# A change to a kernel

A Trainium2 kernel in raw Bass. Each change is traced through the code before it is run; then its result is given, and at the end why.

## The inputs

From the reference program:

~~~python
kernel_name = 'mk_perceiver_d1_seqx_r8_d314b1'
~~~

The reference program's inputs, by name, type and shape:

~~~text
x: float32 [16, 32, 512]
ctx_4096: float32 [16, 512, 512]
L0_xattn_x1_scale: float32 [1]
L0_xattn_x1_zp: float32 [1]
L0_xattn_x2_scale: float32 [1]
L0_xattn_x2_zp: float32 [1]
L0_attn_wq: float32 [512, 512]
L0_attn_bq: float32 [512]
L0_attn_wk: float32 [512, 512]
L0_attn_bk: float32 [512]
L0_attn_wv: float32 [512, 512]
L0_attn_bv: float32 [512]
L0_attn_wl: float32 [512, 512]
L0_attn_bl: float32 [512]
L0_ffn_A_w: float32 [512, 512]
L0_ffn_B_w: float32 [512, 512]
L0_ffn_Wq_w: float32 [16, 512]
L0_ffn_keys: float32 [64, 16]
~~~

## The kernel

This version passes the check below. Parts that the changes do not touch are left out, as marked.

~~~python
from contextlib import ExitStack
import concourse.bass as bass
from concourse import mybir
ALU = mybir.AluOpType
ACT = mybir.ActivationFunctionType
AX_X = mybir.AxisListType.X
F32 = mybir.dt.float32
BF16 = mybir.dt.bfloat16
U8 = mybir.dt.uint8
P = 128
Q = 32
LN_EPS = 1e-5
CENTER = 128.0
NEG = -3.0e38
S = Q // 2
SCALING = 2.0
# ... lines 17 to 19 left out
def view(ap, offset, dims):
    return bass.AP(ap.tensor, ap.offset + offset, [ap.ap[0]] + dims)
def build(nc, x, ctx, quant_in, biases_in, wqT, wkT, wvT, aT, bT, wrT, keysT, out):
    NB, L, D = x.shape
    TILES = NB * L // P
    BPT = P // L
    KC = D // P
    E, RD = keysT.shape[1], keysT.shape[0]
    RANK = aT.shape[1] // E
    H = 32
    HD = D // H
    HALF = KC // 2 * D
    LW = L + 1
    RS = 2 * BPT * LW
    assert L == Q and H == Q and HD == 16 and ctx.shape == (NB, D, D)
    with ExitStack() as stack:
# ... lines 36 to 42 left out
        sem_x_rest_in = sem("x_rest_in")
        sem_scalars_in = sem("scalars_in")
        sem_biases_in = sem("biases_in")
        sem_bias_row = sem("bias_row")
        sem_bias_spread = sem("bias_spread")
        sem_ones_row = sem("ones_row")
# ... lines 49 to 66 left out
        sem_ln1_stats = sem("ln1_stats")
        sem_ln1_mean = sem("ln1_mean")
# ... lines 69 to 74 left out
        sem_q1T_ready = sem("q1T_ready")
# ... lines 76 to 84 left out
        sem_ln2_mean = sem("ln2_mean")
        sem_ln2_eps = sem("ln2_eps")
        sem_ln2_rstd = sem("ln2_rstd")
        sem_h2_ready = sem("h2_ready")
        sem_h2_transposed = sem("h2_transposed")
        sem_h2T_ready = sem("h2T_ready")
# ... lines 91 to 93 left out
        sem_q_biased = sem("q_biased")
        sem_ctx_bf_pool = sem("ctx_bf_pool")
        sem_k_biased = sem("k_biased")
        sem_v_biased = sem("v_biased")
        sem_qT_ready = sem("qT_ready")
        sem_kT_ready = sem("kT_ready")
# ... lines 100 to 117 left out
        sem_h3T_ready = sem("h3T_ready")
# ... lines 119 to 128 left out
        sem_gate_ready = sem("gate_ready")
        sem_gate_sum = sem("gate_sum")
        sem_gate_recip = sem("gate_recip")
        sem_z_done = sem("z_done")
        sem_z_gated = sem("z_gated")
        sem_zg_transposed = sem("zg_transposed")
        sem_zgT_ready = sem("zgT_ready")
        sem_out_done = sem("out_done")
        sem_y_ready = sem("y_ready")
# ... lines 138 to 141 left out
        wq, wk, wv, wa, wb = (sb(n, [P, KC, D]) for n in ("wq", "wk", "wv", "wa", "wb"))
        wr = sb("wr", [P, KC, RD])
        keys = sb("keys", [RD, E])
        biases = sb("biases", [P, 3, D])
        bias_row = sb("bias_row", [1, 3 * D])
        ones_row = sb("ones_row", [1, P])
        ident = sb("ident", [P, P])
# ... lines 149 to 156 left out
        x_sb = sb("x_sb", [P, TILES, D])
# ... lines 158 to 163 left out
        cbf = sb("cbf", [P, BF_SLOTS, KC, D], BF16)
# ... lines 165 to 172 left out
        h2 = sb("h2", [P, D])
        h2T = sb("h2T", [P, KC, P])
        q_sb, k_sb = (sb(n, [P, D + HD]) for n in ("q_sb", "k_sb"))
        v_sb = sb("v_sb", [P, D])
        qT, kT, eT = (sb(n, [P, Q, H]) for n in ("qT", "kT", "eT"))
# ... lines 178 to 182 left out
        attn = sb("attn", [P, D])
        h3 = sb("h3", [P, D])
        h3T = sb("h3T", [P, KC, P])
        router_qT = sb("router_qT", [RD, P])
        r_scores = sb("r_scores", [P, 2, E])
        r_rest = sb("r_rest", [P, E])
        r_top = sb("r_top", [P, 2, 8])
        r_negmax = sb("r_negmax", [P, 1])
        r_exp = sb("r_exp", [P, 2, E])
        gate = sb("gate", [P, E])
        gate_sum = sb("gate_sum", [P, 1])
        gate_recip = sb("gate_recip", [P, 1])
        zg = sb("zg", [P, D])
        zgT = sb("zgT", [P, KC, P])
        q1 = sb("q1", [P, 2, D], BF16)
        h1 = sb("h1", [P, 2, D])
        ps1 = ps("ps1", [P, 2, 512])
        ps_att = ps("ps_att", [P, Q, H])
        ps_a = ps("ps_a", [P, D])
        ps_b = ps("ps_b", [P, D])
# ... lines 203 to 208 stand in the diff
        chunked = lambda w: w.rearrange("(c p) n -> p c n", p=P)
        vector_centres = (2, 3)
        def centred(n):
            by_vector = sum(m <= n for m in vector_centres)
            return (sem_ctx_bf, by_vector) if n in vector_centres else (sem_ctx_bf_pool, n + 1 - by_vector)
        def product_bank(step, tile):
            return (ps_a, ps_b)[(5 * tile + step) % 2]
        block = stack.enter_context(nc.Block())
        @block.sync
        def _(sp):
# ... lines 219 to 226 left out
            def load_x(first, end, landed):
                sp.dma_start(x_sb[:, first:end, :], x_dram[:, first:end, :]).then_inc(landed, 16)
# ... lines 229 to 238 left out
            load_x(2, TILES, sem_x_rest_in)
# ... lines 240 to 243 left out
            sp.dma_start(wa[:, :, :], chunked(aT)).then_inc(sem_a_in, 16)
            sp.dma_start(wb[:, :, :], chunked(bT)).then_inc(sem_b_in, 16)
# ... lines 246 to 256 left out
        def _(pool):
# ... lines 258 to 267 left out
            def rsqrt(norm, t, mean_sem, eps_sem, rstd_sem):
                pool.wait_ge(mean_sem, t + 1)
                nc.gpsimd.tensor_scalar(var_eps[:, norm, t:t + 1], mean_var[:, norm, t, 1:2], LN_EPS, None,
                                        ALU.add).then_inc(eps_sem, 1)
                pool.wait_ge(eps_sem, t + 1)
                nc.gpsimd.tensor_tensor(rstd[:, norm, t:t + 1], var_eps[:, norm, t:t + 1], minus_half[:, :],
                                        ALU.pow).then_inc(rstd_sem, 1)
            def center_ctx(n):
                if n >= NB:
                    return
                pool.wait_ge(sem_ctx_u8, n + 1)
                if n >= BF_SLOTS:
                    pool.wait_ge(sem_stage1_done, n - BF_SLOTS + 1)
                nc.gpsimd.tensor_scalar(cbf[:, n % BF_SLOTS, :, :], cu8[:, n % U8_SLOTS, :], -CENTER, 1.0,
                                        ALU.add, ALU.mult).then_inc(sem_ctx_bf_pool, 1)
            def finish_norm_3(t):
                rsqrt(2, t, sem_ln3_mean, sem_ln3_eps, sem_ln3_rstd)
                pool.wait_ge(sem_ln3_rstd, t + 1)
                nc.gpsimd.tensor_scalar(ln3_shift[:, t:t + 1], mean_var[:, 2, t, 0:1], rstd[:, 2, t:t + 1], -1.0,
                                        ALU.mult, ALU.mult).then_inc(sem_ln3_shift, 1)
            def residual_2(t):
                pool.wait_ge(sem_o_recip, t + 1)
                nc.gpsimd.tensor_tensor(attn[:, :].rearrange("p (h d) -> p h d", d=HD),
                                        oT[:, 0:HD, :].rearrange("p d h -> p h d"),
                                        view(o_recip[:, :], 0, [[1, H], [0, HD]]), ALU.mult).then_inc(sem_o_scaled, 1)
                pool.wait_ge(sem_o_scaled, t + 1)
                nc.gpsimd.tensor_tensor(x_sb[:, t, :], attn[:, :], x_sb[:, t, :], ALU.add).then_inc(sem_x2_ready, 1)
            def finish_norm_2(t):
                rsqrt(1, t, sem_ln2_mean, sem_ln2_eps, sem_ln2_rstd)
                pool.wait_ge(sem_ln2_rstd, t + 1)
                nc.gpsimd.tensor_scalar(ln2_shift[:, t:t + 1], mean_var[:, 1, t, 0:1], rstd[:, 1, t:t + 1], -1.0,
                                        ALU.mult, ALU.mult).then_inc(sem_ln2_shift, 1)
            def finish_norm_1(t):
                rsqrt(0, t, sem_ln1_mean, sem_ln1_eps, sem_ln1_rstd)
            finish_norm_1(0)
            for padded in (q_sb, k_sb):
                nc.gpsimd.memset(padded[:, D:], 0.0).then_inc(sem_q_pad, 1)
            nc.gpsimd.memset(vT[:, :, HD:HD + 1], 1.0).then_inc(sem_v_ones, 1)
            center_ctx(0)
# ... lines 307 to 319 stand in the diff
                if u + 2 < TILES:
                    center_ctx(BPT * (u + 2))
                if u + 1 < TILES:
                    finish_norm_2(u + 1)
                if u + 2 < TILES:
                    center_ctx(BPT * (u + 2) + 1)
                    center_ctx(BPT * (u + 2) + 2)
                    center_ctx(BPT * (u + 2) + 3)
            rsqrt(2, TILES - 1, sem_ln3_mean, sem_ln3_eps, sem_ln3_rstd)
        @block.scalar
        def _(act):
            def quantise_x(t):
                act.wait_ge(sem_ln1_done, t + 1)
                if t == 0:
                    act.wait_ge(sem_recip, 1)
                if t >= 2:
                    act.wait_ge(sem_q1_ready, t - 1)
                nc.scalar.activation(h1_u8[:, t % 2, :], h1[:, t % 2, :], ACT.Identity, bias=sc_in[:, 1:2],
                                     scale=sc_recip[:, 0:1]).then_inc(sem_x_u8, 1)
            def quantise_ctx(n):
# ... lines 340 to 354 left out
            def copy_h2T(t):
                act.wait_ge(sem_h2_transposed, t + 1)
                if t >= 1:
                    act.wait_ge(sem_v_done, t)
                nc.scalar.copy(h2T[:, :, :], ps_t1[:, :]).then_inc(sem_h2T_ready, 1)
            def exp_scores(t, part):
                half = slice(S * part, S * (part + 1))
                act.wait_ge(sem_s_shifted, 2 * t + part + 1)
                nc.scalar.activation(probs[:, half, :], probs[:, half, :], ACT.Exp,
                                     scale=HD ** -0.5).then_inc(sem_s_exp, 1)
            def apply_norm_3(t):
# ... lines 366 to 368 left out
                nc.scalar.activation(h3[:, :], x_sb[:, t, :], ACT.Identity, bias=ln3_shift[:, t:t + 1],
                                     scale=rstd[:, 2, t:t + 1]).then_inc(sem_h3_ready, 1)
            def copy_half(dst, half):
                return nc.scalar.copy(dst[:, KC // 2 * half:KC // 2 * (half + 1), :], ps_t[half][:, 0:D // 2])
            def copy_h3T(t):
                if t >= 1:
                    act.wait_ge(sem_z_done, t)
                for half in range(2):
                    act.wait_ge(sem_h3_transposed, 2 * t + half + 1)
                    copy_half(h3T, half).then_inc(sem_h3T_ready, 1)
            def copy_router_q(t):
# ... lines 380 to 382 left out
                nc.scalar.copy(router_qT[:, :], ps1[0:RD, 0, RS:RS + P]).then_inc(sem_router_q_ready, 1)
            def exp_gates(t):
                act.wait_ge(sem_r_masked, t + 1)
                act.wait_ge(sem_r_negmax, t + 1)
                if t >= 1:
                    act.wait_ge(sem_gate_ready, t)
                nc.scalar.activation(r_exp[:, :, :], r_scores[:, :, :], ACT.Exp,
                                     bias=r_negmax[:, 0:1]).then_inc(sem_r_exp, 1)
            def copy_zgT(t):
                if t >= 1:
                    act.wait_ge(sem_out_done, t)
                for half in range(2):
                    act.wait_ge(sem_zg_transposed, 2 * t + half + 1)
# ... lines 396 to 405 stand in the diff
                nc.scalar.activation(x_sb[:, t, :], x_sb[:, t, :], ACT.Identity, bias=row_term[:, t:t + 1],
                                     scale=1.0).then_inc(sem_x_shifted, 1)
            def apply_norm_2(t):
                act.wait_ge(sem_ln2_shift, t - 1)
                act.wait_ge(sem_h2_transposed, t)
                nc.scalar.activation(h2[:, :], x_sb[:, t, :], ACT.Identity, bias=ln2_shift[:, t:t + 1],
                                     scale=rstd[:, 1, t:t + 1]).then_inc(sem_h2_ready, 1)
            act.dma_start(sc_in[:, :], quant_in.partition_broadcast(P)).then_inc(sem_scalars_in, 16)
            act.dma_start(bias_row[:, :], biases_in.rearrange("(o b) d -> o (b d)", o=1)).then_inc(sem_biases_in, 16)
            quantise_x(0)
# ... lines 416 to 446 stand in the diff
                if u + 2 < TILES:
                    quantise_ctx(BPT * (u + 2))
                copy_router_q(u - 1)
                if u < TILES:
                    exp_scores(u, 0)
                if u + 1 < TILES:
                    apply_norm_2(u + 1)
                if u + 2 < TILES:
                    quantise_ctx(BPT * (u + 2) + 1)
                exp_gates(u - 1)
                if u < TILES:
                    exp_scores(u, 1)
# ... lines 459 to 464 stand in the diff
                    quantise_ctx(BPT * (u + 2) + 3)
        @block.vector
        def _(dve):
            def norm_stats(src, norm, t, stats_sem, mean_sem):
                nc.vector.bn_stats(stats[:, norm, t, :], src).then_inc(stats_sem, 1)
                dve.wait_ge(stats_sem, t + 1)
                nc.vector.bn_aggr(mean_var[:, norm, t, :], stats[:, norm, t, :]).then_inc(mean_sem, 1)
            def norm_apply(dst, src, norm, t, rstd_sem, done_sem):
                dve.wait_ge(rstd_sem, t + 1)
                nc.vector.tensor_scalar(dst, src, mean_var[:, norm, t, 0:1], rstd[:, norm, t:t + 1],
                                        ALU.subtract, ALU.mult).then_inc(done_sem, 1)
            def scalars():
                dve.wait_ge(sem_scalars_in, 16)
                nc.vector.reciprocal(sc_recip[:, :], sc_in[:, :]).then_inc(sem_recip, 1)
                nc.vector.tensor_scalar(sc_off[:, :], sc_in[:, 1:4:2], -1.0, CENTER,
                                        ALU.mult, ALU.add).then_inc(sem_consts, 1)
                nc.vector.tensor_tensor(sc_prod[:, :], sc_in[:, 0:1], sc_in[:, 2:3], ALU.mult).then_inc(sem_consts, 1)
                dve.wait_ge(sem_consts, 2)
                nc.vector.tensor_tensor(sc_row[:, :], sc_off[:, 1:2], sc_prod[:, :], ALU.mult).then_inc(sem_consts, 1)
                nc.vector.tensor_scalar(sc_base[:, :], sc_off[:, 0:1], float(D), None,
                                        ALU.mult).then_inc(sem_consts, 1)
            def center_q1(t):
                dve.wait_ge(sem_x_u8, t + 1)
                if t >= 2:
                    dve.wait_ge(sem_q1_transposed, t - 1)
                nc.vector.tensor_scalar(q1[:, t % 2, :], h1_u8[:, t % 2, :], CENTER, None, ALU.subtract, ALU.add,
                                        accum_out=q1_rowsum[:, t:t + 1]).then_inc(sem_q1_ready, 1)
# ... lines 492 to 498 stand in the diff
                    return
                if n == BPT - 1:
                    dve.wait_ge(sem_half_u8, 1)
                    nc.vector.tensor_scalar(cbf[:, n, 0:KC // 2, :], cu8[:, n, 0:HALF], CENTER, None,
# ... lines 503 to 513 left out
            def finish_product(t):
                dve.wait_ge(sem_stage1_done, BPT * (t + 1))
                ones_col = view(ps1[:, 0, :], L, [[512, 2], [LW, 2 * BPT]])
                nc.vector.tensor_scalar(colsum[:, :].rearrange("p (k g) -> p k g", k=2), ones_col, sc_off[:, 0:1],
                                        None, ALU.mult).then_inc(sem_colsum_scaled, 1)
# ... lines 519 to 521 left out
                for k in range(2):
                    G = 2 * BPT
                    nc.vector.tensor_tensor(
                        y1T[:, 2 * k:2 * k + 2, :].rearrange("p c n -> p (c n)").rearrange("p (g l) -> p g l", l=L),
                        view(ps1[:, k, :], 0, [[LW, G], [1, L]]),
                        view(colsum[:, :], G * k, [[1, G], [0, L]]), ALU.add).then_inc(sem_y1_ready, 1)
            def residual_1(t):
                dve.wait_ge(sem_y1_transposed, t + 1)
                dve.wait_ge(sem_x_shifted, t + 1)
                nc.vector.scalar_tensor_tensor(out=x_sb[:, t, :], in0=ps_t0[:, :], scalar=sc_prod[:, 0:1],
                                               in1=x_sb[:, t, :], op0=ALU.mult, op1=ALU.add).then_inc(sem_x1_ready, 1)
                dve.wait_ge(sem_x1_ready, t + 1)
                norm_stats(x_sb[:, t, :], 1, t, sem_ln2_stats, sem_ln2_mean)
            def norm_2(t):
                if t >= 1:
                    dve.wait_ge(sem_h2_transposed, t)
                norm_apply(h2[:, :], x_sb[:, t, :], 1, t, sem_ln2_rstd, sem_h2_ready)
# ... lines 539 to 546 left out
            def bias_k(t):
                dve.wait_ge(sem_k_done, t + 1)
                if t >= 1:
                    dve.wait_ge(sem_kT_ready, t)
                nc.vector.tensor_tensor(k_sb[:, 0:D], product_bank(1, t)[:, :], biases[:, 1, :],
                                        ALU.add).then_inc(sem_k_biased, 1)
            def bias_v(t):
                dve.wait_ge(sem_v_done, t + 1)
                if t >= 1:
                    dve.wait_ge(sem_vT_ready, t)
                nc.vector.tensor_tensor(v_sb[:, :], product_bank(2, t)[:, :], biases[:, 2, :],
                                        ALU.add).then_inc(sem_v_biased, 1)
            def spread_heads(dst, src, biased, done, t):
                if t == 0:
                    dve.wait_ge(sem_q_pad, 2)
                if t >= 1:
                    dve.wait_ge(sem_scores_done, 2 * t)
                dve.wait_ge(biased, t + 1)
                nc.vector.transpose(dst[:, :, :].rearrange("p i h -> p h i"),
                                    view(src[:, :], 0, [[HD, H], [1, Q]])).then_inc(done, 1)
            def transpose_v(t):
                if t == 0:
                    dve.wait_ge(sem_v_ones, 1)
                if t >= 1:
                    dve.wait_ge(sem_context_done, t)
                dve.wait_ge(sem_v_biased, t + 1)
                nc.vector.transpose(vT[:, :, 0:HD].rearrange("p i d -> p d i"),
                                    v_sb[:, :].rearrange("p (h d) -> p d h", d=HD)).then_inc(sem_vT_ready, 1)
            def softmax_shift(t, part):
                half = slice(S * part, S * (part + 1))
# ... lines 577 to 582 left out
            def transpose_probs(t, part):
                half = slice(S * part, S * (part + 1))
                dve.wait_ge(sem_s_exp, 2 * t + part + 1)
                if t >= 1:
                    dve.wait_ge(sem_context_done, t)
                nc.vector.transpose(eT[:, half, :], probs[:, half, :]).then_inc(sem_eT_ready, 1)
# ... lines 589 to 595 left out
            def residual_2(t):
# ... lines 597 to 601 left out
                nc.vector.tensor_tensor(x_sb[:, t, :], attn[:, :], x_sb[:, t, :], ALU.add).then_inc(sem_x2_ready, 1)
                dve.wait_ge(sem_x2_ready, t + 1)
            def norm_3(t):
                dve.wait_ge(sem_x2_ready, t + 1)
                norm_stats(x_sb[:, t, :], 2, t, sem_ln3_stats, sem_ln3_mean)
            def choose_experts(t):
# ... lines 608 to 610 left out
                nc.vector.tensor_copy(r_scores[:, 0, :], ps1[:, 1, RS:RS + E]).then_inc(sem_r_copied, 1)
# ... lines 612 to 615 left out
                nc.vector.tensor_scalar(r_negmax[:, :], r_top[:, 0, 0:1], -1.0, None,
                                        ALU.mult).then_inc(sem_r_negmax, 1)
# ... lines 618 to 621 left out
            def gates(t):
                dve.wait_ge(sem_r_exp, t + 1)
                nc.vector.tensor_tensor(gate[:, :], r_exp[:, 0, :], r_exp[:, 1, :], ALU.subtract)\
                    .then_inc(sem_gate_ready, 1)
            def sum_gates(t):
                dve.wait_ge(sem_gate_ready, t + 1)
                nc.vector.tensor_reduce(gate_sum[:, :], gate[:, :], AX_X, ALU.add).then_inc(sem_gate_sum, 1)
                dve.wait_ge(sem_gate_sum, t + 1)
                nc.vector.reciprocal(gate_recip[:, :], gate_sum[:, :]).then_inc(sem_gate_recip, 1)
            def gate_z(t):
                dve.wait_ge(sem_gate_ready, t + 1)
                dve.wait_ge(sem_z_done, t + 1)
                if t >= 1:
                    dve.wait_ge(sem_zg_transposed, 2 * t)
                z = product_bank(3, t + 1)
                for half in range(2):
                    experts = slice(E // 2 * half, E // 2 * (half + 1))
                    nc.vector.scalar_tensor_tensor(
                        out=zg[:, :].rearrange("p (e r) -> p e r", e=E)[:, experts],
# ... lines 641 to 646 stand in the diff
                nc.vector.scalar_tensor_tensor(out=x_sb[:, t, :], in0=product_bank(4, t + 1)[:, :],
                                               scalar=gate_recip[:, 0:1], in1=x_sb[:, t, :], op0=ALU.mult,
                                               op1=ALU.add).then_inc(sem_y_ready, 1)
            def last_residual_3():
                t = TILES - 1
                dve.wait_ge(sem_gate_recip, t + 1)
                for half in range(2):
# ... lines 654 to 660 stand in the diff
                if t >= 2:
                    dve.wait_ge(sem_x_u8, t - 1)
                norm_apply(h1[:, t % 2, :], x_sb[:, t, :], 0, t, sem_ln1_rstd, sem_ln1_done)
            def row_sum_term(t):
                dve.wait_ge(sem_q1_ready, t + 1)
                if t == 0:
                    dve.wait_ge(sem_consts, 4)
                nc.vector.tensor_scalar(row_term[:, t:t + 1], q1_rowsum[:, t:t + 1], sc_base[:, 0:1], sc_row[:, 0:1],
                                        ALU.add, ALU.mult).then_inc(sem_row_term, 1)
            scalars()
            dve.wait_ge(sem_x_in, 16)
            norm_stats(x_sb[:, 0, :], 0, 0, sem_ln1_stats, sem_ln1_mean)
            norm_1(0)
            center_q1(0)
            row_sum_term(0)
            copy_q1T(0)
            center_ctx(2)
            center_ctx(3)
# ... lines 679 to 734 stand in the diff
                choose_experts(u - 1)
                if u < TILES - 1:
                    softmax_shift(u, 1)
                    transpose_v(u)
# ... lines 739 to 747 stand in the diff
        def _(pe):
            def transpose_q1(t):
# ... lines 750 to 760 stand in the diff
            def spread_biases():
# ... lines 762 to 770 stand in the diff
                    pe.wait_ge(sem_q1T_ready, t + 1)
                    if t >= 1:
                        pe.wait_ge(sem_y1_ready, 2 * t)
                for b in range(first, end):
                    n = BPT * t + b
                    pe.wait_ge(*centred(n))
                    for m in range(KC):
                        col = (m % 2) * BPT * LW + b * LW
                        for c in range(KC):
                            last = nc.tensor.matmul(ps1[:, m // 2, col:col + LW],
                                                    cbf[:, n % BF_SLOTS, c, m * P:(m + 1) * P],
                                                    q1T[:, t, c, b, :], start=(c == 0), stop=(c == KC - 1))
                    last.then_inc(sem_stage1_done, 1)
            def transpose_y1(t):
                pe.wait_ge(sem_y1_ready, 2 * (t + 1))
                if t == 0:
                    pe.wait_ge(sem_identity, 1)
                    pe.wait_ge(sem_q1T_ready, 1)
                if t == 1:
                    pe.wait_ge(sem_x1_ready, 1)
                if t >= 2:
                    pe.wait_ge(sem_h3T_ready, 2 * (t - 2) + 1)
                for c in range(KC):
                    last = nc.tensor.transpose(ps_t0[:, c * P:(c + 1) * P], y1T[:, c, :], ident[:, :])
                last.then_inc(sem_y1_transposed, 1)
# ... lines 796 to 802 stand in the diff
                    last = nc.tensor.transpose(ps_t1[:, c * P:(c + 1) * P], h2[:, c * P:(c + 1) * P], ident[:, :])
                last.then_inc(sem_h2_transposed, 1)
            def transpose_halves(src, ready, done, t):
                for half in range(2):
                    if ready is sem_z_gated:
                        pe.wait_ge(ready, 2 * t + half + 1)
                    elif half == 0:
                        pe.wait_ge(ready, t + 1)
                    for c in range(KC // 2):
                        channels = slice((KC // 2 * half + c) * P, (KC // 2 * half + c + 1) * P)
                        last = nc.tensor.transpose(ps_t[half][:, c * P:(c + 1) * P], src[:, channels], ident[:, :])
# ... lines 814 to 822 stand in the diff
            def transpose_zg(t):
                pe.wait_ge(sem_x1_ready, min(t + 3, TILES))
                pe.wait_ge(sem_h3T_ready, 2 * (t + 1))
                transpose_halves(zg, sem_z_gated, sem_zg_transposed, t)
            def project(dst, aT, w, done, chunks=range(KC)):
                for c in chunks:
                    last = nc.tensor.matmul(dst[:, :], aT[:, c, :], w[:, c, :], start=(c == 0), stop=(c == KC - 1))
                if c == KC - 1:
                    last.then_inc(done, 1)
            def project_q(t, chunks=range(KC)):
                if chunks[0] == 0:
                    pe.wait_ge(sem_h2T_ready, t + 1)
                    if t == 0:
                        pe.wait_ge(sem_wq_in, 16)
                        pe.wait_ge(sem_bias_spread, 3)
                    if t == 1:
                        pe.wait_ge(sem_k_biased, 1)
                    if t >= 2:
                        pe.wait_ge(sem_z_gated, 2 * (t - 1))
                project(product_bank(0, t), h2T, wq, sem_q_done, chunks)
# ... lines 843 to 848 stand in the diff
                    pe.wait_ge(sem_y_ready, t - 1)
                project(product_bank(1, t), h2T, wk, sem_k_done)
            def project_v(t, chunks):
                if chunks[0] == 0:
                    if t == 0:
                        pe.wait_ge(sem_wv_in, 16)
                    pe.wait_ge(sem_q_biased, t + 1)
                project(product_bank(2, t), h2T, wv, sem_v_done, chunks)
            def router_q(t):
                if t == 0:
                    pe.wait_ge(sem_router_in, 32)
                for c in range(KC):
                    if c % (KC // 2) == 0:
                        pe.wait_ge(sem_h3T_ready, 2 * t + 2 * c // KC + 1)
                    last = nc.tensor.matmul(ps1[0:RD, 0, RS:RS + P], wr[:, c, :], h3T[:, c, :], start=(c == 0),
                                            stop=(c == KC - 1))
                last.then_inc(sem_router_q_done, 1)
            def router_scores(t):
                pe.wait_ge(sem_router_q_ready, t + 1)
                nc.tensor.matmul(ps1[:, 1, RS:RS + E], router_qT[:, :], keys[:, :], start=True,
                                 stop=True).then_inc(sem_router_done, 1)
            def scores(t, part):
                if part == 0:
                    pe.wait_ge(sem_qT_ready, t + 1)
                    pe.wait_ge(sem_kT_ready, t + 1)
                    if t >= 1:
                        pe.wait_ge(sem_oT_ready, t)
                for i in range(S * part, S * (part + 1)):
                    for j in range(BPT):
                        rows = slice(Q * j, Q * j + HD)
                        last = nc.tensor.matmul(ps_att[Q * j:Q * j + H, i, :], qT[rows, i, :], kT[rows, i, :],
                                                start=True, stop=True)
                last.then_inc(sem_scores_done, 1)
            def context(t, part):
# ... lines 883 to 885 left out
                for i in range(S * part, S * (part + 1)):
                    for j in range(BPT):
                        rows = slice(Q * j, Q * (j + 1))
                        last = nc.tensor.matmul(ps_att[rows, i, 0:HD + 1], eT[rows, i, :], vT[rows, i, :],
                                                start=True, stop=True)
                if part == 1:
                    last.then_inc(sem_context_done, 1)
            def bottleneck(t, chunks):
# ... lines 894 to 903 stand in the diff
                if t == 0:
                    pe.wait_ge(sem_b_in, 16)
                pe.wait_ge(sem_v_biased, t + 2)
# ... lines 907 to 962 stand in the diff
                    bottleneck(u - 1, range(KC))
# ... lines 964 to 969 stand in the diff
                    bottleneck(u - 1, first)
                    context(u, 0)
                    bottleneck(u - 1, second)
# ... lines 973 to 987 stand in the diff
_TRANSPOSED = ["L0_attn_wq", "L0_attn_wk", "L0_attn_wv", "L0_ffn_A_w", "L0_ffn_B_w", "L0_ffn_Wq_w", "L0_ffn_keys"]
def kernel(**inputs):
    import numpy as _np
# ... lines 991 to 997 left out
    laid.append(("biases", _np.stack([_np.asarray(inputs[n]) for n in _BIASES])))
# ... lines 999 to 1007 left out
~~~

## The check

Each version is built for the chip and then run in the instruction-level simulator with its race detector on. The run must end, and the outputs must be finite and agree with the reference within bounds. A version can fail by a data race, a semaphore race, a deadlock, NaN or inf, wrong values, a read of memory that it has not written, or a refusal by the build. The simulator fills memory that was never written with NaN and refuses most reads of bytes that still belong to an earlier tile.

## Change 1, to the kernel above

~~~diff
--- before.py
+++ after.py
@@ -203,6 +203,9 @@
         ps_t0 = ps("ps_t0", [P, 512])
         ps_t1 = ps("ps_t1", [P, 512])
         ps_t = [ps_t0, ps_t1]
+        bias_banks = [ps_a[:, :], ps_b[:, :], ps_att[:, 0:S, :].rearrange("p i h -> p (i h)")]
+        last_z = [ps_att[:, S * half:S * half + S // 2, :].rearrange("p i h -> p (i h)") for half in range(2)]
+        q1_banks = [ps_t0, ps_b, ps_t0, ps_t0]
         x_dram = x.rearrange("b l d -> (b l) d").rearrange("(t p) d -> p t d", p=P)
         out_dram = out.rearrange("b l d -> (b l) d").rearrange("(t p) d -> p t d", p=P)
         ctx_dram = ctx.rearrange("n (p c) d -> n p (c d)", c=KC)
@@ -307,13 +310,16 @@
             center_ctx(1)
             finish_norm_1(1)
             rsqrt(1, 0, sem_ln2_mean, sem_ln2_eps, sem_ln2_rstd)
+            pool.wait_ge(sem_h2_ready, 1)
             for n in range(BPT, 2 * BPT):
                 center_ctx(n)
+            rsqrt(1, 1, sem_ln2_mean, sem_ln2_eps, sem_ln2_rstd)
+            pool.wait_ge(sem_h2_ready, 2)
+            center_ctx(2 * BPT)
             finish_norm_1(2)
+            for n in range(2 * BPT + 1, 3 * BPT):
+                center_ctx(n)
             finish_norm_1(3)
-            rsqrt(1, 1, sem_ln2_mean, sem_ln2_eps, sem_ln2_rstd)
-            for n in range(2 * BPT, 3 * BPT):
-                center_ctx(n)
             for u in range(1, TILES):
                 residual_2(u - 1)
                 finish_norm_3(u - 1)
@@ -396,10 +402,10 @@
                     copy_half(zgT, half).then_inc(sem_zgT_ready, 1)
             def copy_bias(i):
                 act.wait_ge(sem_bias_row, i + 1)
-                nc.scalar.copy(biases[:, i, :], (ps_a, ps_b)[i % 2][:, :]).then_inc(sem_bias_spread, 1)
+                nc.scalar.copy(biases[:, i, :], bias_banks[i]).then_inc(sem_bias_spread, 1)
             def copy_q1T(t):
                 act.wait_ge(sem_q1_transposed, t + 1)
-                src = ps_t[t % 2][:, 0:D // 2].bitcast(BF16).rearrange("p (c b l) -> p c b l", c=KC, l=L)
+                src = q1_banks[t][:, 0:D // 2].bitcast(BF16).rearrange("p (c b l) -> p c b l", c=KC, l=L)
                 nc.scalar.copy(q1T[:, t, :, :, 0:L], src).then_inc(sem_q1T_ready, 1)
             def shift_x(t):
                 act.wait_ge(sem_row_term, t + 1)
@@ -416,31 +422,27 @@
             for n in range(BPT):
                 quantise_ctx(n)
             shift_x(0)
+            quantise_x(1)
             for i in range(3):
                 copy_bias(i)
             quantise_ctx(BPT)
-            quantise_x(1)
             copy_h2T(0)
-            quantise_ctx(BPT + 1)
             copy_q1T(1)
             shift_x(1)
-            quantise_ctx(BPT + 2)
-            quantise_ctx(BPT + 3)
+            for n in range(BPT + 1, 2 * BPT):
+                quantise_ctx(n)
+            exp_scores(0, 0)
+            quantise_ctx(2 * BPT)
+            copy_h2T(1)
+            exp_scores(0, 1)
+            quantise_ctx(2 * BPT + 1)
             quantise_x(2)
-            quantise_x(3)
-            quantise_ctx(2 * BPT)
-            exp_scores(0, 0)
-            exp_scores(0, 1)
+            quantise_ctx(2 * BPT + 2)
             copy_q1T(2)
             shift_x(2)
-            copy_h2T(1)
-            quantise_ctx(2 * BPT + 1)
-            quantise_ctx(2 * BPT + 2)
             quantise_ctx(2 * BPT + 3)
+            quantise_x(3)
             for u in range(1, TILES + 1):
-                if u == 1:
-                    copy_q1T(3)
-                    shift_x(3)
                 if u < TILES:
                     apply_norm_3(u - 1)
                 copy_h3T(u - 1)
@@ -459,6 +461,9 @@
                 if u + 2 < TILES:
                     quantise_ctx(BPT * (u + 2) + 2)
                 copy_zgT(u - 1)
+                if u == 1:
+                    copy_q1T(3)
+                    shift_x(3)
                 if u + 1 < TILES:
                     copy_h2T(u + 1)
                 if u + 2 < TILES:
@@ -492,7 +497,7 @@
             def copy_q1T(t):
                 dve.wait_ge(sem_q1_transposed, t + 1)
                 dve.wait_ge(sem_ones_q1, 1)
-                src = ps_t[t % 2][:, 0:D // 2].bitcast(BF16).rearrange("p (c b l) -> p c b l", c=KC, l=L)
+                src = q1_banks[t][:, 0:D // 2].bitcast(BF16).rearrange("p (c b l) -> p c b l", c=KC, l=L)
                 nc.vector.tensor_copy(q1T[:, t, :, :, 0:L], src).then_inc(sem_q1T_ready, 1)
             def center_ctx(n):
                 if n >= NB:
@@ -641,6 +646,18 @@
                         in0=z[:, :].rearrange("p (e r) -> p e r", e=E)[:, experts], scalar=SCALING,
                         in1=view(gate[:, :], E // 2 * half, [[1, E // 2], [0, RANK]]), op0=ALU.mult,
                         op1=ALU.mult).then_inc(sem_z_gated, 1)
+            def last_gate_z():
+                t = TILES - 1
+                dve.wait_ge(sem_gate_ready, t + 1)
+                dve.wait_ge(sem_zg_transposed, 2 * t)
+                for half in range(2):
+                    experts = slice(E // 2 * half, E // 2 * (half + 1))
+                    dve.wait_ge(sem_z_done, t + 1 + half)
+                    nc.vector.scalar_tensor_tensor(
+                        out=zg[:, :].rearrange("p (e r) -> p e r", e=E)[:, experts],
+                        in0=last_z[half].rearrange("p (e r) -> p e r", r=RANK), scalar=SCALING,
+                        in1=view(gate[:, :], E // 2 * half, [[1, E // 2], [0, RANK]]), op0=ALU.mult,
+                        op1=ALU.mult).then_inc(sem_z_gated, 1)
             def residual_3(t):
                 dve.wait_ge(sem_out_done, t + 1)
                 dve.wait_ge(sem_gate_recip, t + 1)
@@ -654,7 +671,7 @@
                     columns = slice(D // 2 * half, D // 2 * (half + 1))
                     dve.wait_ge(sem_out_done, t + 1 + half)
                     nc.vector.scalar_tensor_tensor(out=x_sb[:, t, columns],
-                                                   in0=product_bank(4 - half, t + 1)[:, 0:D // 2],
+                                                   in0=(ps_a, ps_b)[half][:, 0:D // 2],
                                                    scalar=gate_recip[:, 0:1], in1=x_sb[:, t, columns],
                                                    op0=ALU.mult, op1=ALU.add).then_inc(sem_y_ready, 1)
             def norm_1(t):
@@ -679,56 +696,55 @@
             dve.wait_ge(sem_x1_in, 16)
             norm_stats(x_sb[:, 1, :], 0, 1, sem_ln1_stats, sem_ln1_mean)
             finish_product(0)
+            norm_1(1)
             residual_1(0)
-            norm_1(1)
+            center_q1(1)
             norm_2(0)
-            center_q1(1)
             row_sum_term(1)
             bias_q(0)
             spread_heads(qT, q_sb, sem_q_biased, sem_qT_ready, 0)
             bias_k(0)
             spread_heads(kT, k_sb, sem_k_biased, sem_kT_ready, 0)
-            dve.wait_ge(sem_x_rest_in, 16)
-            for t in range(2, TILES):
-                norm_stats(x_sb[:, t, :], 0, t, sem_ln1_stats, sem_ln1_mean)
             finish_product(1)
-            bias_v(0)
-            norm_1(2)
-            norm_1(3)
             residual_1(1)
             softmax_shift(0, 0)
+            norm_2(1)
+            bias_v(0)
+            transpose_v(0)
+            transpose_probs(0, 0)
             softmax_shift(0, 1)
+            dve.wait_ge(sem_x_rest_in, 16)
+            norm_stats(x_sb[:, 2, :], 0, 2, sem_ln1_stats, sem_ln1_mean)
+            transpose_probs(0, 1)
+            norm_1(2)
+            norm_stats(x_sb[:, 3, :], 0, 3, sem_ln1_stats, sem_ln1_mean)
             center_q1(2)
             row_sum_term(2)
-            transpose_v(0)
-            norm_2(1)
-            transpose_probs(0, 0)
-            transpose_probs(0, 1)
-            center_q1(3)
-            row_sum_term(3)
             for u in range(1, TILES + 1):
                 if 2 <= u < TILES:
                     residual_3(u - 2)
                 transpose_context(u - 1)
                 if u < TILES:
                     bias_q(u)
+                    spread_heads(qT, q_sb, sem_q_biased, sem_qT_ready, u)
                     norm_3(u - 1)
+                    bias_k(u)
+                    spread_heads(kT, k_sb, sem_k_biased, sem_kT_ready, u)
                     if u + 1 < TILES:
                         finish_product(u + 1)
-                    spread_heads(qT, q_sb, sem_q_biased, sem_qT_ready, u)
-                    bias_k(u)
-                    spread_heads(kT, k_sb, sem_k_biased, sem_kT_ready, u)
                     softmax_shift(u, 0)
                     if u + 1 < TILES:
                         residual_1(u + 1)
+                    if u == 1:
+                        norm_1(3)
                     bias_v(u)
                     transpose_probs(u, 0)
                 else:
                     residual_2(u - 1)
                     norm_stats(x_sb[:, u - 1, :], 2, u - 1, sem_ln3_stats, sem_ln3_mean)
-                    residual_3(u - 2)
                     dve.wait_ge(sem_h3_transposed, 2 * (u - 1))
                     norm_apply(h3[:, :], x_sb[:, u - 1, :], 2, u - 1, sem_ln3_rstd, sem_h3_ready)
+                    residual_3(u - 2)
                 if u == TILES - 1:
                     transpose_v(u)
                     softmax_shift(u, 1)
@@ -739,9 +755,15 @@
                 if u == TILES - 1:
                     transpose_probs(u, 1)
                 gates(u - 1)
-                gate_z(u - 1)
+                if u < TILES:
+                    gate_z(u - 1)
+                else:
+                    last_gate_z()
                 if u < TILES - 1:
                     transpose_probs(u, 1)
+                if u == 1:
+                    center_q1(3)
+                    row_sum_term(3)
                 sum_gates(u - 1)
             last_residual_3()
         @block.tensor
@@ -750,11 +772,13 @@
                 pe.wait_ge(sem_q1_ready, t + 1)
                 if t == 0:
                     pe.wait_ge(sem_identity_bf, 1)
-                elif t == 2:
+                if t == 1:
+                    pe.wait_ge(sem_bias_spread, 2)
+                if t == 2:
                     pe.wait_ge(sem_x1_ready, 2)
-                else:
-                    pe.wait_ge(sem_h2T_ready, (t + 1) // 2)
-                dst = ps_t[t % 2][:, 0:D // 2].bitcast(BF16)
+                if t == 3:
+                    pe.wait_ge(sem_zgT_ready, 1)
+                dst = q1_banks[t][:, 0:D // 2].bitcast(BF16)
                 for c in range(KC):
                     last = nc.tensor.transpose(dst[:, c * P:(c + 1) * P], q1[:, t % 2, c::KC], ident_bf[:, :])
                 last.then_inc(sem_q1_transposed, 1)
@@ -762,9 +786,7 @@
                 pe.wait_ge(sem_biases_in, 16)
                 pe.wait_ge(sem_ones_row, 1)
                 for i in range(3):
-                    if i == 2:
-                        pe.wait_ge(sem_bias_spread, 1)
-                    nc.tensor.matmul((ps_a, ps_b)[i % 2][:, :], ones_row[:, :], bias_row[:, D * i:D * (i + 1)],
+                    nc.tensor.matmul(bias_banks[i], ones_row[:, :], bias_row[:, D * i:D * (i + 1)],
                                      start=True, stop=True).then_inc(sem_bias_row, 1)
             def product(t, first=0, end=BPT):
                 if first == 0:
@@ -796,7 +818,7 @@
             def transpose_h2(t):
                 pe.wait_ge(sem_h2_ready, t + 1)
                 if t == 1:
-                    pe.wait_ge(sem_q1T_ready, 2)
+                    pe.wait_ge(sem_h2T_ready, 1)
                 if t >= 2:
                     pe.wait_ge(sem_zgT_ready, 2 * (t - 1))
                 for c in range(KC):
@@ -814,9 +836,10 @@
                     last.then_inc(done, 1)
             def transpose_h3(t):
                 if t == 0:
-                    pe.wait_ge(sem_q1T_ready, TILES)
+                    pe.wait_ge(sem_q1T_ready, 3)
                 else:
                     pe.wait_ge(sem_zgT_ready, 2 * t)
+                    pe.wait_ge(sem_q1T_ready, TILES)
                 if t + 1 < TILES:
                     pe.wait_ge(sem_h2T_ready, t + 2)
                 transpose_halves(h3, sem_h3_ready, sem_h3_transposed, t)
@@ -843,6 +866,7 @@
             def project_k(t):
                 if t == 0:
                     pe.wait_ge(sem_wk_in, 16)
+                    pe.wait_ge(sem_q1T_ready, 2)
                 if t == 1:
                     pe.wait_ge(sem_v_biased, 1)
                 if t >= 2:
@@ -894,10 +918,7 @@
                 if chunks[0] == 0:
                     if t == 0:
                         pe.wait_ge(sem_a_in, 16)
-                    if t + 1 < TILES:
-                        pe.wait_ge(sem_k_biased, t + 2)
-                    else:
-                        pe.wait_ge(sem_y_ready, t)
+                    pe.wait_ge(sem_k_biased, t + 2)
                 project(product_bank(3, t + 1), h3T, wa, sem_z_done, chunks)
             def output(t):
                 pe.wait_ge(sem_zgT_ready, 2 * t + 1)
@@ -907,56 +928,70 @@
                 project(product_bank(4, t + 1), zgT, wb, sem_out_done, range(0, KC // 2))
                 pe.wait_ge(sem_zgT_ready, 2 * t + 2)
                 project(product_bank(4, t + 1), zgT, wb, sem_out_done, range(KC // 2, KC))
-            def last_output():
-                for half in range(2):
-                    for c in range(KC):
-                        if half == 0 and c % (KC // 2) == 0:
-                            pe.wait_ge(sem_zgT_ready, 2 * (TILES - 1) + 2 * c // KC + 1)
-                        last = nc.tensor.matmul(product_bank(4 - half, TILES)[:, 0:D // 2], zgT[:, c, :],
-                                                wb[:, c, D // 2 * half:D // 2 * (half + 1)], start=(c == 0),
-                                                stop=(c == KC - 1))
+            def last_z_half(half, chunks):
+                for c in chunks:
+                    last = nc.tensor.matmul(last_z[half], h3T[:, c, :], wa[:, c, D // 2 * half:D // 2 * (half + 1)],
+                                            start=(c == 0), stop=(c == KC - 1))
+                if c == KC - 1:
+                    last.then_inc(sem_z_done, 1)
+            def last_transpose_zg(half):
+                pe.wait_ge(sem_z_gated, 2 * (TILES - 1) + half + 1)
+                pe.wait_ge(sem_h3T_ready, 2 * TILES)
+                for c in range(KC // 2 * half, KC // 2 * (half + 1)):
+                    last = nc.tensor.transpose(ps_t[half][:, c % (KC // 2) * P:(c % (KC // 2) + 1) * P],
+                                               zg[:, c * P:(c + 1) * P], ident[:, :])
+                last.then_inc(sem_zg_transposed, 1)
+            def last_output(half, chunks):
+                if half == 0:
+                    pe.wait_ge(sem_zgT_ready, 2 * (TILES - 1) + chunks[-1] // (KC // 2) + 1)
+                for c in chunks:
+                    last = nc.tensor.matmul((ps_a, ps_b)[half][:, 0:D // 2], zgT[:, c, :],
+                                            wb[:, c, D // 2 * half:D // 2 * (half + 1)], start=(c == 0),
+                                            stop=(c == KC - 1))
+                if c == KC - 1:
                     last.then_inc(sem_out_done, 1)
             def keep_clock_up(count):
                 for _ in range(count):
                     nc.tensor.matmul(ps1[:, 0, 512 - P:512], ident[:, :], ident[:, :], start=True, stop=True)
             first, second = range(0, KC // 2), range(KC // 2, KC)
+            most, rest = range(0, KC - 1), range(KC - 1, KC)
             transpose_q1(0)
             spread_biases()
             product(0)
             transpose_y1(0)
+            transpose_q1(1)
             keep_clock_up(8)
             transpose_h2(0)
             project_q(0)
-            transpose_q1(1)
             project_k(0)
             product(1, 0, BPT - 1)
             project_v(0, first)
             product(1, BPT - 1, BPT)
+            scores(0, 0)
+            transpose_y1(1)
             project_v(0, second)
-            transpose_y1(1)
-            scores(0, 0)
             scores(0, 1)
-            transpose_q1(2)
             transpose_h2(1)
             project_q(1, first)
             context(0, 0)
             project_q(1, second)
+            transpose_q1(2)
             context(0, 1)
             for u in range(1, TILES):
                 if u >= 2:
                     project_q(u)
-                if u + 1 < TILES:
+                    if u + 1 < TILES:
+                        product(u + 1)
+                project_k(u)
+                if u == 1:
                     product(u + 1)
-                if u == 1:
-                    transpose_q1(3)
-                project_k(u)
-                project_v(u, first)
+                project_v(u, most)
                 transpose_h3(u - 1)
                 scores(u, 0)
                 if u + 1 < TILES:
                     transpose_y1(u + 1)
                 router_q(u - 1)
-                project_v(u, second)
+                project_v(u, rest)
                 router_scores(u - 1)
                 scores(u, 1)
                 if u + 1 < TILES:
@@ -964,6 +999,8 @@
                     context(u, 0)
                     transpose_zg(u - 1)
                     output(u - 1)
+                    if u == 1:
+                        transpose_q1(3)
                     transpose_h2(u + 1)
                     context(u, 1)
                 else:
@@ -973,15 +1010,21 @@
                     context(u, 1)
                     transpose_zg(u - 1)
                     output(u - 1)
-                    keep_clock_up(16)
+                    keep_clock_up(5)
             t = TILES - 1
             transpose_h3(t)
             router_q(t)
-            bottleneck(t, range(0, 1))
+            last_z_half(0, range(0, 1))
             router_scores(t)
-            bottleneck(t, range(1, KC))
-            transpose_zg(t)
-            last_output()
+            last_z_half(0, range(1, KC))
+            last_z_half(1, first)
+            last_transpose_zg(0)
+            last_z_half(1, second)
+            last_output(0, first)
+            last_transpose_zg(1)
+            last_output(1, first)
+            last_output(0, second)
+            last_output(1, second)
 _PLAIN = ["x", "ctx_4096"]
 _QUANT = ["L0_xattn_x1_scale", "L0_xattn_x1_zp", "L0_xattn_x2_scale", "L0_xattn_x2_zp"]
 _BIASES = ["L0_attn_bq", "L0_attn_bk", "L0_attn_bv"]
~~~

### Trace

1. Hunks in order.
- Allocations: `bias_banks` (ps_a, ps_b, ps_att bank 0), `last_z` (256 columns in each ps_att bank), `q1_banks` (ps_t0, ps_b, ps_t0, ps_t0).
- Pool: waits on sem_h2_ready 1 and 2; norm 1 of tiles 2 and 3 spread among centrings 8 to 11.
- ACT helpers: `copy_bias` and `copy_q1T` read the new banks.
- ACT order: quantise_x(1) earlier, exp_scores(0, ·) earlier, quantise_x(3) last before the loop, copy_q1T(3)/shift_x(3) after copy_zgT(0).
- DVE helpers: `copy_q1T` bank, new `last_gate_z`, `last_residual_3` banks.
- DVE order: norm_1(3) moves into trip u=1 after residual_1(2); center_q1(3)/row_sum_term(3) to its end.
- PE helpers: waits of `transpose_q1`, `spread_biases`, `transpose_h2`, `transpose_h3`, `project_k`, `bottleneck`; new last-tile functions.
- PE order: q1 transposes moved, project_v split as most/rest, keep_clock_up(5), new tail.

2. Constants: L=32, BPT=4, KC=4, D=512, and wq is [P, KC, D]. TILES is 4, as `q1_banks` has four entries and the code handles tiles 0 to 3. S=16, and ps_att is 4 KiB a partition, so each half of it is one 2 KiB bank. `bias_banks[2]` is 16*32=512 fp32, exactly one bank. `last_z[half]` is 8*32=256 fp32, inside one bank. Both fit the Trainium skill's PSUM rule of at most 512 fp32 in one bank per matmul.

3. Does the bias spread race without its old wait? It writes ps_a, ps_b and ps_att bank 0, three different banks. `project_q(0)` waits `sem_bias_spread` 3 before ps_a is overwritten, and scores(0, 0) follows on PE. Closed by that wait.

4. Does transpose_q1(1) in ps_b collide? It waits `sem_bias_spread` 2, so ACT has finished the copy out of ps_b. project_k(0), the next writer of ps_b, has the new `pe.wait_ge(sem_q1T_ready, 2)`, which follows the ACT copy. Increment 1 of that semaphore is DVE's; PE waits for it in transpose_y1(0) before it transposes q1(1), so the two increments are ordered.

5. First stretch, progress. ACT quantise_x(1) needs `sem_ln1_done` 2. DVE gives it in norm_1(1), after finish_product(0), which needs stage1_done 4. PE reaches product(0) without any ACT bias copy. Pool finish_norm_1(1) precedes its new h2 wait. residual_1(0) needs x_shifted 1, and shift_x(0) stands before quantise_x(1). This stretch runs.

6. Pool's wait on h2_ready 1: DVE norm_2(0) needs ln2_rstd 1, which Pool issued just before. Wait on h2_ready 2: norm_2(1) needs ln2_rstd 2, also issued before it, and residual_1(1) needs y1_transposed 2. PE gets there after scores(0, 0) and product(1), whose centrings 4 to 7 come before this Pool wait. ACT quantises 5 to 7 before exp_scores(0, 0). The slot waits of `quantise_ctx` are in left-out lines. Nothing printed blocks here.

7. Second stretch. DVE: softmax_shift(0, 0), norm_2(1), bias_v(0), transpose_v(0), transpose_probs(0, 0), softmax_shift(0, 1). PE: project_v(0, second), scores(0, 1), transpose_h2(1). ACT: copy_h2T(1), exp_scores(0, 1), quantise_ctx(9), quantise_x(2). The last needs ln1_done 3 from norm_1(2), whose rstd Pool makes after center_ctx(8), already quantised. transpose_q1(2) needs q1_ready 3 and x1_ready 2; ps_t0 is free then. ACT goes on through copy_q1T(2), shift_x(2) and quantise_ctx(11).

8. ACT now stands at quantise_x(3): `act.wait_ge(sem_ln1_done, t + 1)` is a wait for 4. Increments so far are norm_1(0), (1) and (2), which is 3. Who gives the fourth? Only norm_1(3), which DVE now issues in trip u=1, after `residual_1(u + 1)`. Can DVE reach it while ACT is held?

9. DVE trip u=1: transpose_context(0), bias_q(1), spread, norm_3(0), bias_k(1), spread, finish_product(2), softmax_shift(1, 0), residual_1(2), norm_1(3). residual_1(2) has `dve.wait_ge(sem_y1_transposed, t + 1)`, so 3. The waits of softmax_shift are left out and are not needed for the argument.

10. PE trip u=1: project_k(1), product(2), project_v(1, most), transpose_h3(0), scores(1, 0), transpose_y1(2). The third y1_transposed increment therefore lies behind transpose_h3(0). Its printed waits: q1T_ready 3 (met), h2T_ready 2 (met), and in `transpose_halves` at half 0 `pe.wait_ge(ready, t + 1)`, which is h3_ready 1.

11. Who makes h3_ready 1? ACT apply_norm_3(0), `.then_inc(sem_h3_ready, 1)`. The DVE writer of h3 stands only in the `else` of trip u=4. ACT issues apply_norm_3(0) at the top of its loop, directly after quantise_x(3). The ACT stream is in order, so a held wait holds everything behind it.

12. The cycle: ACT quantise_x(3) waits for DVE norm_1(3); DVE is held at residual_1(2), if not earlier, for PE transpose_y1(2); PE is held at transpose_h3(0) for ACT apply_norm_3(0), behind quantise_x(3). Before the change norm_1(3) stood ahead of DVE's loop, so quantise_x(3) needed nothing from trip 1. Pool's finish_norm_1(3) does complete, as quantise_ctx(11) precedes, but it cannot free DVE.

13. Remaining places, briefly. transpose_q1(3) waits zgT_ready 1, which frees ps_t0 after ACT's first half copy. `last_z` waits on nothing new, but PE issues it after context(3, 1) and router_q(3), whose h3T descends from DVE residual_2(3), after transpose_context(3). In `last_output`, half 0 waits zgT_ready 7, then 8 for the second chunks. All of this lies beyond the hang.

14. Weighing: the race suspicions met before the cycle close on printed waits. The three-engine cycle has every link printed and holds on any schedule. The forecast is that the run stops early in trip u=1 with ACT, PE and DVE waiting on one another.

Verdict before the run: it deadlocks (chance of passing: 3 in 100).

### Result

The version deadlocked.

~~~text
DeadlockException: Deadlock detected!
simulate(): machine quiescent with 15 timeline(s) still parked — deadlock:
  Core 0: DVE waits for PE, PE waits for ACT, ACT waits for DVE.
  Core 0: DVE is stuck at I-556 (TensorReduce, kernel.py:583): scores_done (Sem159) is 2 and must be >= 3. PE I-1440 (Matmult, kernel.py:903) would add 1, but comes 68 instructions after I-1370, where PE is stuck; 5 more instructions would add to it.
  Core 0: PE is stuck at I-1370 (Matmult, kernel.py:835): h3_ready (Sem174) is 0 and must be >= 1. ACT I-305 (Activation, kernel.py:375) would add 1, but comes 2 instructions after I-302, where ACT is stuck; 3 more instructions would add to it.
  Core 0: ACT is stuck at I-302 (EventSemaphore, just before kernel.py:343): ln1_done (Sem129) is 3 and must be >= 4. DVE I-568 (TensorScalarPtr, kernel.py:479) would add 1, but comes 7 instructions after I-556, where DVE is stuck.
  Cor
~~~

## Trying a fix

Step 12 names this cycle: ACT I-302 has ln1_done 3 of 4, PE I-1370 h3_ready 0 of 1. DVE I-556 stops earlier than residual_1(2), on scores_done 2 of 3. quantise_x(3) must follow apply_norm_3(0), so it moves behind apply_norm_2(2); norm_1(3) stays.

~~~diff
--- before.py
+++ after.py
@@ -442,5 +442,4 @@
             shift_x(2)
             quantise_ctx(2 * BPT + 3)
-            quantise_x(3)
             for u in range(1, TILES + 1):
                 if u < TILES:
@@ -454,4 +453,6 @@
                 if u + 1 < TILES:
                     apply_norm_2(u + 1)
+                if u == 1:
+                    quantise_x(3)
                 if u + 2 < TILES:
                     quantise_ctx(BPT * (u + 2) + 1)
~~~

ACT can now issue apply_norm_3(0), which frees PE and then DVE. apply_norm_2(2) already depends on the statistics in residual_1(2), and norm_1(3) comes next on DVE, so the moved wait adds no cycle. center_q1(3) and copy_q1T(3) still follow in time, and no count or buffer changes. The remaining risk is a fault in later trips or in the new last-tile code, which the hang hid; their printed waits appear to close. Chance of passing: 88 in 100.

The patched version passed the check.

The pass confirms that the ring was the only fault the check met. The patch cures it and adds no wait; the version was not run on a chip. "quantise_x(3) must follow apply_norm_3(0)" holds while `norm_1(3)` stays where the change put it. With `norm_1(3)` after `row_sum_term(2)`, ahead of the vector loop, the early call could likely stay, though that was not run and takes back part of the change. Given up is the quantising of tile 3 ahead of trip u=1.

## Why change 1 failed

Each engine's stream is in order, so a held wait also holds every producer queued behind it; this follows from the code. The debugging page of the Trainium skill names unsatisfiable semaphore waits as a cause of hangs. Before the change the same `quantise_x(3)` line was protected by `norm_1(3)` standing ahead of the vector loop. A chip would hang too (not run).

The trace in hindsight. Steps 8 to 12 decided it, and they hold. Step 12 had the vector engine "held at residual_1(2), if not earlier"; the message settles that it is earlier. The y1_transposed edge to `transpose_y1(2)` also lies behind `transpose_h3(0)`, but is not reached. Step 9 left the body of `softmax_shift` unseen and did not rest on it. Step 12's remark that Pool's `finish_norm_1(3)` completes leans on left-out slot counts and waits; the patched version's pass agrees with it. That version keeps the new banks and tail of steps 3, 4 and 13, and the check found no race there.

To carry over. When a producer such as `norm_1(3)` moves from before an engine's loop into a trip of it, check each consumer's place in the other engines' in-order streams: list what stands behind the consumer's wait, and whether the producer's new predecessors need any of it.
